# A change to a kernel

A Trainium2 kernel in raw Bass for eight cores. Each change is traced through the code before it is run; then its result is given, and at the end why.

## The inputs

From the reference program:

~~~python
kernel_name = 'mk_seq_preln_d1_jaxref_2048_41bc7e'
def setup_inputs(seed: int = 0):
    np.random.seed(seed)
    _w = jnp.asarray
    def _L0_attn_setup():
        import jax, jax.numpy as jnp
        import numpy as np
        B, S, DIM = (2, 2048, 2048)
        H, HD = (16, 128)
        WIN = 512
        ROPE_BASE = 10000.0
        INIT_STD = 0.02
        def _rope(x, cos, sin):
            x1 = x[..., 0::2]
            x2 = x[..., 1::2]
            c = cos[None, None]
            s = sin[None, None]
            r1 = x1 * c - x2 * s
            r2 = x1 * s + x2 * c
            return jnp.stack([r1, r2], axis=-1).reshape(x.shape)
        key = jax.random.key(seed)
        ks = jax.random.split(key, 5)
        x = jax.random.normal(ks[0], (B, S, DIM), dtype=jnp.float32)
        Wq = jax.random.normal(ks[1], (DIM, DIM), dtype=jnp.float32) * INIT_STD
        Wk = jax.random.normal(ks[2], (DIM, DIM), dtype=jnp.float32) * INIT_STD
        Wv = jax.random.normal(ks[3], (DIM, DIM), dtype=jnp.float32) * INIT_STD
        Wo = jax.random.normal(ks[4], (DIM, DIM), dtype=jnp.float32) * INIT_STD
        return {'x': x, 'Wq': Wq, 'Wk': Wk, 'Wv': Wv, 'Wo': Wo}
    _L0_attn_in = _L0_attn_setup()
    def _L0_ffn_setup():
        import jax, jax.numpy as jnp
        import numpy as np
        key = jax.random.key(seed)
        k1, k2, k3, k4, k5 = jax.random.split(key, 5)
        B, L, H, N = (2, 2048, 2048, 8192)
        x = jax.random.normal(k1, (B, L, H), dtype=jnp.float32)
        W0 = jax.random.normal(k2, (N, H), dtype=jnp.float32) * (1.0 / np.sqrt(H))
        bias0 = jax.random.normal(k3, (N,), dtype=jnp.float32) * 0.02
        W1 = jax.random.normal(k4, (H, N), dtype=jnp.float32) * (1.0 / np.sqrt(N))
        bias1 = jax.random.normal(k5, (H,), dtype=jnp.float32) * 0.02
        return {'x': x, 'W0': W0, 'bias0': bias0, 'W1': W1, 'bias1': bias1}
    _L0_ffn_in = _L0_ffn_setup()
    _d = {
        "L0_attn_x": _L0_attn_in["x"],
        "L0_attn_Wq": _L0_attn_in["Wq"],
        "L0_attn_Wk": _L0_attn_in["Wk"],
        "L0_attn_Wv": _L0_attn_in["Wv"],
        "L0_attn_Wo": _L0_attn_in["Wo"],
        "L0_ffn_W0": _L0_ffn_in["W0"],
        "L0_ffn_bias0": _L0_ffn_in["bias0"],
        "L0_ffn_W1": _L0_ffn_in["W1"],
        "L0_ffn_bias1": _L0_ffn_in["bias1"],
    }
    _x0 = _d["L0_attn_x"]
    _d["L0_attn_x"] = jax.random.normal(jax.random.fold_in(jax.random.key(seed), 1), (2, 8192, 2048), dtype=_x0.dtype)
    del _x0
    return _d
~~~

## The kernel

This version passes the check below. Parts that the changes do not touch are left out, as marked.

~~~python
import numpy as np
import ml_dtypes
from contextlib import ExitStack
import concourse.bass as bass
import concourse.mybir as mybir
from concourse.bass_utils import run_bass_kernel_spmd
F32 = mybir.dt.float32
BF16 = mybir.dt.bfloat16
AF = mybir.ActivationFunctionType
OP = mybir.AluOpType
BF = ml_dtypes.bfloat16
B, S, D, H, HD, WIN = 2, 8192, 2048, 16, 128, 512
TOWN = 2048
CTX = TOWN + WIN
DFF = 8192
SCALE = float(HD) ** -0.5
NEGM = -1.0e9
EPS = 1e-5
NU = 8
NT1 = CTX // 128
NT2 = TOWN // 128
NPROJ = 28 * NU
NITEM = NPROJ + 4 * NT2
NSTEP = 32 * NU
NGRP = NSTEP // 4
WR1 = 8
WR2 = 7
NKC, NVC, NQC = 6, 6, 4
# ... lines 29 to 39 left out
ITEMS = proj_items()
ITEM_AT = {it: k for k, it in enumerate(ITEMS)}
LAST_OF_BLOCK = {(u, b): max(k for k, it in enumerate(ITEMS[:NPROJ]) if it[1:3] == (u, b))
                 for u in range(NU) for b in range(5)}
ROPES = [k for k, it in enumerate(ITEMS) if it[0] in "KQ"]
# ... lines 45 to 49 left out
def step_of(i):
    u, r = divmod(i, 32)
    qb, r = divmod(r, 8)
    hh, qc = divmod(r, 4)
    return u, qb, hh, qc
def last_step(u, qb):
    return (u * 4 + qb) * 8 + 7
# ... lines 57 to 63 stand in the diff
        pos = 28 * u + 14 + r * 7 / 8
    return int(2 * pos)
def plan():
    at = {}
    for i in range(NSTEP):
# ... lines 69 to 118 stand in the diff
                ev.append(("T2", (w - 5) // 4, 0))
# ... lines 120 to 126 stand in the diff
    ev += [("F2", 1, fc) for fc in range(4)]
    return ev
PLAN = plan()
T_USE = {}
for _e in PLAN:
    if _e[0] in ("T", "T2"):
        T_USE[_e] = len(T_USE)
def evicted(k):
    if ITEMS[k][0] == "V":
        return "sVev", V_NO[k] + 1
    return "sDrel", DREL_NO[k] + 1
# ... lines 138 to 148 left out
    half, r = divmod(j, 128)
# ... lines 150 to 153 left out
    half, kind, a, q = ring2(j)
# ... lines 155 to 157 left out
def build_nc():
    nc = bass.Bass("TRN2", target_bir_lowering=False, dynamic_dma_scratch_size=16384)
    def dram_in(name, shape, dtype=F32):
        return nc.dram_tensor(name, shape, dtype, kind="ExternalInput").ap()
# ... lines 162 to 167 left out
    bias1_b = dram_in("bias1_b", [128, D])
# ... lines 169 to 172 left out
    y_sp = nc.dram_tensor("y_sp", [TOWN, D], F32, kind="Internal").ap()
# ... lines 174 to 176 left out
    def sb(name, cols, dtype, kb):
        return nc.alloc_sbuf_tensor_at(name, [128, cols], dtype, offset=base + int(kb * KB))
# ... lines 179 to 183 left out
    msk = sb("msk_s", 3200, BF16, 144)
    sneg = [sb(f"sneg{j}", 640, F32, 150.25 + 2.5 * j) for j in range(2)]
    pex = [sb(f"pex{j}", 640, BF16, 155.25 + 1.25 * j) for j in range(3)]
    pT = [sb(f"pT{j}", 3072, BF16, 159 + 5 * j) for j in range(2)]
    ost = [sb(f"ost{j}", 512, BF16, 169 + j) for j in range(2)]
    tab = [sb(f"tab{j}", 1024, F32, 172 + 4 * j) for j in range(2)]
    e2 = [sb(f"e2{j}", 512, F32, 180 + 2 * j) for j in range(2)]
# ... lines 191 to 194 left out
    lnb = [sb(f"lnb{j}", D, BF16, 160 + 4 * j) for j in range(2)]
    wo = [sb(f"wo{j}", 8192, BF16, 16 * j) for j in range(4)]
    oT = [sb("oT0", 8192, BF16, 188), sb("oT1", 8192, BF16, 64)]
    yt = [sb(f"yt{j}", D, F32, 80 + 8 * j) for j in range(3)]
    l2s = [sb(f"l2s{j}", D, BF16, 104 + 4 * j) for j in range(2)]
    ln2b = [sb(f"ln2b{j}", D, BF16, 172 + 4 * j) for j in range(2)]
# ... lines 201 to 208 stand in the diff
    stats = sb("stats", 48, F32, 204.5625)
    aggr = sb("aggr", 8, F32, 204.8125)
    nmean = sb("nmean", 4, F32, 204.875)
    rstdl = sb("rstdl", 4, F32, 204.9375)
    rstd = sb("rstd", 4, F32, 205)
    nmr = sb("nmr", 4, F32, 205.0625)
    mneg = sb("mneg", 8, F32, 205.125)
    sums = sb("sums", 8, F32, 205.1875)
    rec = sb("rec", 8, F32, 205.25)
    ctx = ExitStack()
    with ctx:
        e = ctx.enter_context
        psA = e(nc.psum_tensor("psA", [128, 1024], F32))
# ... lines 222 to 243 stand in the diff
        with nc.Block() as blk:
            @blk.gpsimd
            def _(p):
                for j in range(6 * NU):
                    u, r = divmod(j, 6)
# ... lines 249 to 262 left out
                for fc in range(4):
                    p.wait_ge(sem["sP"], LAST_OF_BLOCK[(NU - 1, fc)] + 1)
                    for q in range(4):
                        p.dma_start(wo[fc][:, q * 2048:(q + 1) * 2048],
                                    wo_r[4 * fc + q, :, :]).then_inc(sem[f"sWo{fc}"], 16)
                p.wait_ge(sem["sO"], NGRP)
                for j in range(256):
                    half, kind, a, q = ring2(j)
                    if j >= WR2:
                        name, value = ring2_end(j - WR2)
                        p.wait_ge(sem[name], value)
                    src = w0_r[a, :, :] if kind == "w0" else w1_r[16 * a + q, :, :]
                    p.dma_start(wf[j % WR2][:], src).then_inc(sem[f"sWf{j % WR2}"], 16)
            @blk.sync
            def _(s):
# ... lines 278 to 282 left out
                        if n > 0:
                            s.wait_ge(sem[f"sOst{j}"], 16 * n)
# ... lines 285 to 300 stand in the diff
                        if t >= 4:
                            s.wait_ge(sem["sLn"], t - 3)
                        s.dma_start(xb[t % 4][:], x_ctx[t * 128:(t + 1) * 128, :]
                                    ).then_inc(sem[f"sX{t % 4}"], 16)
                    elif ev[0] == "TB":
                        n = ev[1]
                        if n >= 2:
                            uo, bo = divmod(n - 2, 5)
                            lastk = max(k for k in ROPES if k <= LAST_OF_BLOCK[(uo, bo)])
                            s.wait_ge(sem["sKQ"], ROPE_NO[lastk] + 1)
# ... lines 311 to 317 stand in the diff
                        gi = ev[1]
                        u, qb, hh, _q = step_of(4 * gi)
                        h = 2 * u + hh
                        s.wait_ge(sem["sOe"], gi + 1)
                        s.dma_start(o_sp[qb, :, h * 512:(h + 1) * 512], ost[gi % 2][:]
                                    ).then_inc(sem[f"sOst{gi % 2}"], 16)
# ... lines 324 to 327 left out
                    elif ev[0] == "P" and ev[2] == 0:
                        k = ev[1]
                        w = k - NPROJ
                        if w == -4:
                            s.wait_ge(sem["sP"], LAST_OF_BLOCK[(NU - 2, 4)] + 1)
                            s.dma_start(yt[0][:], x_ctx[WIN:WIN + 128, :]
                                        ).then_inc(sem["sXy0"], 16)
                        if w == -2:
                            s.wait_ge(sem["sP"], ITEM_AT[("K", NU - 1, 4, 1)] + 1)
# ... lines 337 to 342 stand in the diff
                        if w == 8:
                            ost_done(4 * (8 * (NU - 1)) // 4 + 3)
# ... lines 345 to 349 left out
                        if w == 34:
                            ost_done(NGRP - 1)
                            s.wait_ge(sem["sP"], NPROJ + 32)
                            s.dma_start(oT[1][:], o_sp[3, :, :]).then_inc(sem["sOT1"], 16)
                        if w == 46:
                            s.wait_ge(sem["sL2s0"], 16 * 4)
                            s.wait_ge(sem["sL2s1"], 16 * 4)
# ... lines 357 to 370 stand in the diff
                    elif ev[0] == "T2" and ev[2] == 1:
                        t = ev[1]
                        s.wait_ge(sem["sTc"], T_USE[("T2", t, 1)] + 1)
                        s.dma_start(l2_sp[t // 8, :, t % 8, :], l2s[t % 2][:]
                                    ).then_inc(sem[f"sL2s{t % 2}"], 16)
                    elif ev[0] == "F1":
                        if ev[1:] == (0, 60):
# ... lines 378 to 384 stand in the diff
                        if half == 0 and fc == 0:
                            s.wait_ge(sem["sL2s0"], 16 * 8)
                            s.wait_ge(sem["sL2s1"], 16 * 8)
                            s.wait_ge(sem["sF1"], 64)
                            s.dma_start(l2T[:].rearrange("p (t f) -> p t f", t=8), l2_sp[1, :, :, :]
                                        ).then_inc(sem["sL2ld"], 16)
                        for t in range(8):
                            ei = 32 * half + 8 * fc + t
# ... lines 393 to 403 stand in the diff
                for ev in PLAN:
                    if ev[0] == "LT":
                        t = ev[1]
                        tn.wait_ge(sem["sLn"], t + 1)
                        for r, done, name in ((0, "sLTa", "sLda"), (1, "sLTb", "sLdb")):
                            if t:
                                tn.wait_ge(sem[name], t)
                            for jj in range(8):
                                ic = 8 * r + jj
                                ins = tn.transpose(
                                    psS16[:, r * 1024 + jj * 128:r * 1024 + (jj + 1) * 128],
                                    lnb[t % 2][:, ic * 128:(ic + 1) * 128], idm[:])
                            ins.then_inc(sem[done], 1)
                    elif ev[0] == "P":
                        k, half = ev[1:]
                        kind, u, b, x = ITEMS[k]
                        pb = bank(k % 4)
                        if half == 0:
                            if k >= 4:
                                name, value = evicted(k - 4)
                                tn.wait_ge(sem[name], value)
                            if kind in "KVQ":
                                if u == 0 and kind == "K" and x == 0:
                                    tn.wait_ge(sem["sLda"], 4 * (b + 1))
# ... lines 428 to 439 left out
                        if kind in "KQ":
                            w = wr[(6 * u + x + (4 if kind == "Q" else 0)) % WR1]
                            for i in range(8 * half, 8 * half + 8):
                                ins = tn.matmul(pb, w[:, i * 128:(i + 1) * 128],
                                                ln1T[b][:, i * 512:(i + 1) * 512],
# ... lines 445 to 452 stand in the diff
                                                            i * 512 + (tt + 1) * 128],
                                                w[:, (i % 8) * 256:(i % 8 + 1) * 256],
                                                start=(i == 0), stop=(i == 15))
                        else:
                            ob = oT[(u // 4) % 2]
                            for h in range(8 * half, 8 * half + 8):
                                ins = tn.matmul(pb, ob[:, h * 512 + (u % 4) * 128:
# ... lines 460 to 462 left out
                        if half == 1:
                            ins.then_inc(sem["sP"], 1)
                    elif ev[0] == "S":
                        i = ev[1]
                        u, qb, hh, qc = step_of(i)
                        if hh == 0 and qc == 0:
                            lastk = ITEM_AT[("Q", u, qb + 1, 1)]
                            tn.wait_ge(sem["sKQ"], ROPE_NO[lastk] + 1)
                        if i:
                            tn.wait_ge(sem["sTtr"], i)
                        else:
                            tn.wait_ge(sem["sLda"], NT1)
                            tn.wait_ge(sem["sLdb"], NT1)
                        qt = qc_[(4 * u + qb) % NQC][:, hh * 512 + qc * 128:hh * 512 + (qc + 1) * 128]
# ... lines 477 to 492 stand in the diff
                        n = T_USE[ev]
                        tn.wait_ge(sem["sNrm"], i + 1)
                        if n:
                            tn.wait_ge(sem["sTc"], n)
                        for j in range(5):
                            ins = tn.transpose(psT16[:, j * 128:(j + 1) * 128],
                                               pex[i % 3][:, j * 128:(j + 1) * 128], idm[:])
                        ins.then_inc(sem["sT"], 1)
                    elif ev[0] == "O":
                        gi = ev[1]
                        u, qb, hh, _q = step_of(4 * gi)
                        tn.wait_ge(sem["sTc"], T_USE[("T", 4 * gi + 3)] + 1)
                        tn.wait_ge(sem["sVev"], V_NO[ITEM_AT[("V", u, qb + 1, 1)]] + 1)
                        if gi:
                            tn.wait_ge(sem["sOe"], gi)
                        for n, jc in enumerate((3, 4, 0, 1, 2, 5, 6, 7)):
                            lo, hi = max(0, jc - 4), min(3, jc)
                            vt = vc[(5 * u + qb + jc // 4) % NVC][
                                :, (jc % 4) * 256 + hh * 128:(jc % 4) * 256 + (hh + 1) * 128]
                            off = lo * 640 + (jc - lo) * 128
                            cnt = hi - lo + 1
                            if cnt == 1:
                                src = pT[gi % 2][:, off:off + 128]
                            else:
                                src = pT[gi % 2][:, off:off + cnt * 512].rearrange(
                                    "p (q c) -> p q c", c=512)[:, :, 0:128]
                            ins = tn.matmul(psTO[:, 512 + lo * 128:512 + (hi + 1) * 128], vt, src,
                                            start=(n == 0), stop=(n == 7))
                        ins.then_inc(sem["sO"], 1)
                    elif ev[0] == "T2":
                        t, r = ev[1:]
                        n = T_USE[ev]
                        if r == 0:
                            tn.wait_ge(sem["sLa2"], t + 1)
                        tn.wait_ge(sem["sTc"], n)
                        for jj in range(8):
                            ic = 8 * r + jj
                            ins = tn.transpose(psT16[:, jj * 128:(jj + 1) * 128],
                                               ln2b[t % 2][:, ic * 128:(ic + 1) * 128], idm[:])
                        ins.then_inc(sem["sT"], 1)
                    elif ev[0] == "F1":
# ... lines 534 to 546 stand in the diff
                            tn.wait_ge(sem["sGel"], 64 * half + n - 1)
                        lv = l2T[:].rearrange("p (t i c) -> p t i c", t=8, i=16)
                        for i in range(16):
                            for c in range(2):
                                ins = tn.matmul(pp[:, c * 512:(c + 1) * 512],
# ... lines 552 to 554 left out
                        ins.then_inc(sem["sF1"], 1)
                    elif ev[0] == "F2":
                        half, fc = ev[1:]
# ... lines 558 to 560 left out
                        for t, n in F2_ORDER:
# ... lines 562 to 565 left out
                            if n == 0:
                                if fc:
                                    tn.wait_ge(sem["sFe"], 8 * fn - 8 + t + 1)
# ... lines 569 to 573 left out
                                    tn.wait_ge(sem["sFe"], 28 + t + 1)
# ... lines 575 to 579 left out
                            bk = (t + 4) % 8 if half == 0 else t
# ... lines 581 to 584 left out
                                ins.then_inc(sem["sF2"], 1)
                            elif t == 7 and n % 4 == 3 and 7 <= n < 56:
                                ins.then_inc(sem["sW1"], 1)
            @blk.scalar
            def _(sc):
                al = [0]
                def rstd_chain(t, done, src, dst, free):
# ... lines 592 to 604 left out
                    sc.wait_ge(sem["sAl"], al[0])
                    if free is not None:
                        sc.wait_ge(sem[free[0]], free[1])
                    return sc.activation(dst[:], src[:], AF.Identity, scale=rstd[:, j:j + 1],
                                         bias=nmr[:, j:j + 1])
                for ev in PLAN:
                    if ev[0] == "L":
                        t = ev[1]
                        ins = rstd_chain(t, ("sSt", t + 1), xb[t % 4], lnb[t % 2],
                                         ("sLTb", t - 1) if t >= 2 else None)
                        ins.then_inc(sem["sLn"], 1)
                    elif ev[0] == "LT":
                        t = ev[1]
                        sc.wait_ge(sem["sLTb"], t + 1)
                        dst = ln1T[t // 4][:].rearrange("p (i s) -> p i s", i=16)[
                            :, 8:16, (t % 4) * 128:(t % 4 + 1) * 128]
                        sc.copy(dst, psS16[:, 1024:2048].rearrange("p (i s) -> p i s", i=8)
                                ).then_inc(sem["sLdb"], 1)
                    elif ev[0] == "RA":
                        k = ev[1]
                        kind, u, b, x = ITEMS[k]
                        pb = bank(k % 4)
                        if kind == "Y":
                            continue
                        sc.wait_ge(sem["sP"], k + 1)
                        if kind in "KQ":
# ... lines 631 to 637 stand in the diff
                                    ).then_inc(sem["sE2"], 1)
                        else:
                            c = 5 * u + b
                            if c >= NVC:
                                uo, bo = divmod(c - NVC, 5)
                                sc.wait_ge(sem["sO"], chunk_end(uo, bo) // 4 + 1)
                            sc.copy(vc[c % NVC][:, x * 512:(x + 1) * 512], pb
                                    ).then_inc(sem["sVev"], 1)
                    elif ev[0] == "E":
                        i = ev[1]
                        sc.wait_ge(sem["sTtr"], i + 1)
                        if i >= 3:
                            sc.wait_ge(sem["sT"], T_USE[("T", i - 3)] + 1)
                        sc.activation(pex[i % 3][:], sneg[i % 2][:], AF.Exp,
# ... lines 652 to 657 stand in the diff
                        if gi >= 2:
                            sc.wait_ge(sem[f"sOst{gi % 2}"], 16 * (gi // 2))
                        sc.copy(ost[gi % 2][:], psTO[:, 512:1024]).then_inc(sem["sOe"], 1)
                    elif ev[0] == "LA":
                        t = ev[1]
                        free = ("sT", T_USE[("T2", t - 2, 1)] + 1) if t >= 2 else None
                        ins = rstd_chain(t, ("sYs", t + 1), yt[t % 3], ln2b[t % 2], free)
                        ins.then_inc(sem["sLa2"], 1)
                    elif ev[0] == "F1":
                        half, n = ev[1:]
                        if half == 0 and n == 0:
                            sc.wait_ge(sem["sB0"], 16)
                        if half == 0 and n == 40:
                            for j in range(3):
                                sc.wait_ge(sem[f"sYst{j}"], 16 * ((NT2 - 1 - j) // 3 + 1))
# ... lines 673 to 691 stand in the diff
                        j = t % 4
                        v.wait_ge(sem[f"sX{j}"], 16 * (t // 4 + 1))
                        so = (t % 2) * 24
                        for q in range(4):
                            ins = v.bn_stats(stats[:, so + 6 * q:so + 6 * q + 6],
                                             xb[j][:, q * 512:(q + 1) * 512])
                        ins.then_inc(sem["sRec"], 1)
# ... lines 699 to 704 left out
                        v.tensor_scalar(nmean[:, j:j + 1], aggr[:, 2 * j:2 * j + 1], -1.0, None,
                                        OP.mult).then_inc(sem["sSt"], 1)
                    elif ev[0] == "LT":
# ... lines 708 to 711 left out
                        v.tensor_copy(dst, psS16[:, 0:1024].rearrange("p (i s) -> p i s", i=8)
                                      ).then_inc(sem["sLda"], 1)
                    elif ev[0] == "RD":
                        k = ev[1]
                        kind, u, b, x = ITEMS[k]
                        pb = bank(k % 4)
                        if kind in "KQ":
                            r = ROPE_NO[k]
                            n = 5 * u + b
                            v.wait_ge(sem[f"sTab{n % 2}"], 16 * (n // 2 + 1))
                            v.wait_ge(sem["sE2"], r + 1)
                            v.tensor_tensor(tt1[r % 2][:], pb, tab[n % 2][:, 0:512], OP.mult
                                            ).then_inc(sem["sDrel"], 1)
                            v.tensor_tensor(tt2[r % 2][:], e2[r % 2][:], tab[n % 2][:, 512:1024],
                                            OP.mult).then_inc(sem["sRp"], 1)
# ... lines 727 to 738 left out
                            v.tensor_tensor(dst[:, x * 512:(x + 1) * 512], tt1[r % 2][:],
                                            tt2[r % 2][:], OP.add).then_inc(sem["sKQ"], 1)
                        elif kind == "Y":
                            t, fc = u, b
# ... lines 743 to 747 left out
                            v.tensor_tensor(yc, pb, yc, OP.add).then_inc(sem["sDrel"], 1)
                            v.wait_ge(sem["sDrel"], DREL_NO[k] + 1)
                            so = (t % 2) * 24
                            v.bn_stats(stats[:, so + 6 * fc:so + 6 * fc + 6], yc
                                       ).then_inc(sem["sYa"], 1)
                    elif ev[0] == "LA":
# ... lines 754 to 756 left out
                        v.wait_ge(sem["sYa"], 4 * t + 4)
                        v.bn_aggr(aggr[:, 2 * j:2 * j + 2], stats[:, so:so + 24]
                                  ).then_inc(sem["sRec"], 1)
                        nst[0] += 1
# ... lines 761 to 766 stand in the diff
                        if i == 0:
                            v.wait_ge(sem["sMsk"], 16)
                            v.wait_ge(sem["sLn"], NT1)
                        if i >= 2:
                            v.wait_ge(sem["sE"], i - 1)
                        v.wait_ge(sem["sS"], i + 1)
                        if qb == 0:
                            slab = 640 * (qc + 1)
                            sc_, mk_ = psS[:, 0:640], msk[:, slab:slab + 640]
                        else:
                            sc_ = psS[:].rearrange("p (h c) -> p h c", h=2)[:, :, 0:128]
                            mk_ = msk[:, 0:1024].rearrange("p (h c) -> p h c", h=2)[:, :, 0:128]
                        v.tensor_tensor(sc_, sc_, mk_, OP.add).then_inc(sem["sMka"], 1)
                        v.wait_ge(sem["sMka"], i + 1)
                        v.tensor_scalar(sneg[i % 2][:], psS[:, 0:640], -SCALE, 3.0e38,
                                        OP.mult, OP.min, accum_out=mneg[:, i % 8:i % 8 + 1]
                                        ).then_inc(sem["sTtr"], 1)
                    elif ev[0] == "N":
                        i = ev[1]
# ... lines 786 to 788 left out
                        nst[0] += 1
# ... lines 790 to 803 stand in the diff
                            v.wait_ge(sem[f"sL2s{t % 2}"], 16 * (t // 2))
                        v.wait_ge(sem["sT"], T_USE[ev] + 1)
                        v.tensor_copy(l2s[t % 2][:, r * 1024:(r + 1) * 1024], psT16[:, 0:1024]
# ... lines 807 to 824 stand in the diff
    wq = np.asarray(inputs["L0_attn_Wq"], dtype=np.float32)
# ... lines 826 to 847 left out
    bias1_b = np.ascontiguousarray(np.broadcast_to(b1.reshape(1, D), (128, D)))
# ... lines 849 to 861 left out
        pos = np.maximum(np.arange(r0, r0 + CTX), 0).astype(np.float32)
# ... lines 863 to 872 left out
        for qc in range(4):
# ... lines 874 to 878 left out
        msk = np.concatenate(slabs, axis=1).astype(BF)
# ... lines 880 to 892 left out
~~~

## The check

Each version is built for the chip and then run in the instruction-level simulator with its race detector on. The run must end, and the outputs must be finite and agree with the reference within bounds. A version can fail by a data race, a semaphore race, a deadlock, NaN or inf, wrong values, a read of memory that it has not written, or a refusal by the build. The simulator fills memory that was never written with NaN and refuses most reads of bytes that still belong to an earlier tile. The race detector takes semaphore waits and drains, with what follows from them, as order. Queue order serves between TensorE's matmuls and transposes, except in the row-tile case below; on another engine it does not order a compute instruction's write after an earlier compute instruction's read, whatever the distance. It also counts as data races, when nothing orders them, two engines on one PSUM bank and 32-partition quadrant, reads included; two matmuls from different row tiles of one tiling mode into one bank and quadrant; and two Pool instructions in which different Q7 cores both read or both write the same 16 partitions, the cores being counted from each operand's start partition. A wait on an engine's compute instruction covers its earlier compute instructions. Most reads of SBUF or PSUM bytes last written under another tensor's name are refused, padding included.

## Change 1, to the kernel above

~~~diff
--- before.py
+++ after.py
@@ -57,7 +57,7 @@
 def step_slot(i):
     u, r = divmod(i, 32)
     if u == 0:
-        pos = 22 + r * 6 / 8
+        pos = 23 + r * 23 / 32
     elif u == 1:
         pos = 46 + r * 6 / 8
     else:
@@ -69,50 +69,55 @@
         h = step_slot(i)
         assert h not in at
         at[h] = i
+    drain = {step_slot(NSTEP - 1) + 2 * d: NSTEP - 1 + d for d in (1, 2, 3, 4)}
     lns = {}
     for t in range(4, NT1):
         b, j = divmod(t, 4)
-        h = 2 * (LAST_OF_BLOCK[(0, b - 2)] + 1 if b > 1 else 0) + (2 * j if b == 1 else 3 * j)
-        lns.setdefault(h, []).append(("L", t))
-        lns.setdefault(h + 2, []).append(("LT", t))
+        h = 2 * (LAST_OF_BLOCK[(0, b - 2)] + 1 if b > 1 else 0) + (2 * j + 2 if b == 1 else 3 * j + 2)
+        assert h not in lns
+        lns[h] = t
     ev = [("X", t) for t in range(4)] + [("TB", 0), ("TB", 1)]
     for t in range(4):
         ev += [("L", t), ("X", t + 4)]
         if t:
             ev.append(("LT", t - 1))
-    ev.append(("LT", 3))
+    ev += [("L", 4), ("X", 8), ("LT", 3), ("L", 5), ("X", 9)]
     blocks = {2 * LAST_OF_BLOCK[(u, b)] + 2: 5 * u + b for u in range(NU) for b in range(5)}
     wo_ready = {2 * LAST_OF_BLOCK[(NU - 1, b)] + 2: b for b in range(4)}
     for h in range(2 * NITEM):
         k, half = divmod(h, 2)
         i = at.get(h)
-        for what, t in lns.get(h, ()):
-            ev.append((what, t))
-            if what == "L" and t + 4 < NT1:
-                ev.append(("X", t + 4))
-            if t == NT1 - 1 and what == "LT":
-                ev.append(("MSK", 0))
-        if i is not None:
-            ev.append(("S", i))
         if not half and k:
             ev.append(("RA", k - 1))
         if i is not None:
-            ev.append(("E", i))
+            ev += [("S", i), ("E", i)]
         if not half and k:
             ev.append(("RD", k - 1))
             if ITEMS[k - 1][0] == "Y" and ITEMS[k - 1][2] == 3:
                 ev.append(("LA", ITEMS[k - 1][1]))
+            if ITEMS[k - 1][0] == "Y" and ITEMS[k - 1][2] == 0 and ITEMS[k - 1][1]:
+                ev.append(("YB", ITEMS[k - 1][1] - 1))
+        if h in lns:
+            t = lns[h]
+            ev.append(("LT", t))
+            if t + 2 < NT1:
+                ev.append(("L", t + 2))
+                if t + 6 < NT1:
+                    ev.append(("X", t + 6))
+            if t + 2 == NT1 - 1:
+                ev.append(("MSK", 0))
         if h in blocks and blocks[h] + 2 < 5 * NU:
             ev.append(("TB", blocks[h] + 2))
         ev.append(("P", k, half))
+        if i is None:
+            i = drain.get(h)
         if i is not None:
-            ev.append(("N", i))
-            if i:
-                ev.append(("T", i - 1))
-            if i >= 2 and (i - 2) % 4 == 3:
-                ev.append(("O", (i - 2) // 4))
-            if i == NSTEP - 1:
-                ev += [("T", i), ("O", NGRP - 1)]
+            if 1 <= i <= NSTEP:
+                ev.append(("N", i - 1))
+            if 2 <= i <= NSTEP + 1:
+                ev.append(("T", i - 2))
+            if i >= 3 and (i - 3) % 4 == 3:
+                ev.append(("O", (i - 3) // 4))
         if ITEMS[k][0] == "Y" and half:
             w = k - NPROJ
             if w % 4 == 1 and w >= 5:
@@ -120,7 +125,7 @@
             if w % 4 == 2 and w >= 6:
                 ev.append(("T2", (w - 6) // 4, 1))
     ev += [("RD", NITEM - 1), ("LA", NT2 - 1), ("F1", 0, 0), ("T2", NT2 - 1, 0),
-           ("F1", 0, 1), ("T2", NT2 - 1, 1)]
+           ("F1", 0, 1), ("T2", NT2 - 1, 1), ("YB", NT2 - 1)]
     ev += [("F1", 0, n) for n in range(2, 64)]
     ev += [("F2", 0, fc) for fc in range(4)]
     ev += [("F1", 1, n) for n in range(64)]
@@ -201,8 +206,8 @@
     wf = [sb(f"wf{j}", 2048, BF16, 112 + 4 * j) for j in range(WR2)]
     l2T = sb("l2T", 8 * 2048, BF16, 140)
     g = [sb(f"g{n}", 1024, BF16, 2 * n if n < 56 else 188 + 2 * (n - 56)) for n in range(64)]
-    b1c = [sb(f"b1c{j}", 512, F32, 172 + 2 * j) for j in range(2)]
-    yb = [sb(f"yb{j}", 512, F32, 176 + 2 * j) for j in range(6)]
+    b1t = sb("b1t", D, F32, 180)
+    yb = [sb(f"yb{j}", 512, F32, 172 + 2 * j) for j in range(8)]
     idm = sb("idm_s", 128, BF16, 204)
     bias0 = sb("bias0_s", 64, F32, 204.25)
     eps_t = sb("eps_t", 1, F32, 204.5)
@@ -222,22 +227,21 @@
         psB = e(nc.psum_tensor("psB", [128, 1024], F32))
         psS = e(nc.psum_tensor("psS", [128, 1024], F32))
         psTO = e(nc.psum_tensor("psTO", [128, 1024], F32))
-        pairs = [psA, psB, psS, psTO]
+        wide = [psA, psB, psS, psTO]
         psS16 = psS.bitcast(BF16)
         psT16 = psTO.bitcast(BF16)
         def bank(n):
-            return pairs[n // 2][:, (n % 2) * 512:(n % 2) * 512 + 512]
+            return wide[n // 2][:, (n % 2) * 512:(n % 2) * 512 + 512]
         names = (["sIdm", "sB0", "sMsk", "sSt", "sAl", "sLn", "sLTa", "sLTb", "sLda", "sLdb",
                   "sP", "sVev", "sDrel", "sE2", "sRp", "sKQ", "sS", "sMka", "sTtr", "sE", "sRec",
                   "sNrm", "sT", "sTc", "sO", "sOe", "sYa", "sYs", "sLa2", "sF1", "sGel",
-                  "sF2", "sW1", "sFe", "sBd", "sL2ld"]
+                  "sF2", "sW1", "sFe", "sB1", "sYadd", "sL2ld"]
                  + [f"sX{j}" for j in range(4)] + [f"sTab{j}" for j in range(2)]
                  + [f"sWr{j}" for j in range(WR1)] + [f"sWf{j}" for j in range(WR2)]
                  + [f"sWo{j}" for j in range(4)] + [f"sOst{j}" for j in range(2)]
                  + [f"sOT{j}" for j in range(2)] + [f"sXy{j}" for j in range(3)]
                  + [f"sYst{j}" for j in range(3)] + [f"sL2s{j}" for j in range(2)]
-                 + [f"sB1c{j}" for j in range(2)] + [f"sYb{j}" for j in range(6)]
-                 + [f"sOut{j}" for j in range(6)])
+                 + [f"sYb{j}" for j in range(8)] + [f"sOut{j}" for j in range(8)])
         sem = {n: e(nc.semaphore(n)) for n in names}
         def chunk_end(u, b):
             return last_step(u, min(b, 3))
@@ -285,16 +289,11 @@
                 def load_yb(ei):
                     half, r = divmod(ei, 32)
                     fc, t = divmod(r, 8)
-                    if t == 0:
-                        if 4 * half + fc >= 2:
-                            s.wait_ge(sem["sBd"], 8 * (4 * half + fc - 1))
-                        s.dma_start(b1c[fc % 2][:], bias1_b[:, fc * 512:(fc + 1) * 512]
-                                    ).then_inc(sem[f"sB1c{fc % 2}"], 16)
-                    if ei >= 6:
-                        s.wait_ge(sem[f"sOut{ei % 6}"], 16 * (ei // 6))
+                    if ei >= 8:
+                        s.wait_ge(sem[f"sOut{t}"], 16 * (ei // 8))
                     row = (half * 8 + t) * 128
-                    s.dma_start(yb[ei % 6][:], y_sp[row:row + 128, fc * 512:(fc + 1) * 512]
-                                ).then_inc(sem[f"sYb{ei % 6}"], 16)
+                    s.dma_start(yb[t][:], y_sp[row:row + 128, fc * 512:(fc + 1) * 512]
+                                ).then_inc(sem[f"sYb{t}"], 16)
                 for ev in PLAN:
                     if ev[0] == "X":
                         t = ev[1]
@@ -311,7 +310,7 @@
                         s.dma_start(tab[n % 2][:], tab_in[n % 5, :, :]
                                     ).then_inc(sem[f"sTab{n % 2}"], 16)
                     elif ev[0] == "MSK":
-                        s.wait_ge(sem["sLn"], NT1)
+                        s.wait_ge(sem["sLn"], NT1 - 1)
                         s.dma_start(msk[:], msk_in).then_inc(sem["sMsk"], 16)
                         s.dma_start(bias0[:], bias0_t).then_inc(sem["sB0"], 16)
                     elif ev[0] == "O":
@@ -337,6 +336,8 @@
                             s.dma_start(yt[1][:], x_ctx[WIN + 128:WIN + 256, :]
                                         ).then_inc(sem["sXy1"], 16)
                         if w == 1:
+                            s.wait_ge(sem["sKQ"], len(ROPES))
+                            s.dma_start(b1t[:], bias1_b).then_inc(sem["sB1"], 16)
                             s.wait_ge(sem["sP"], NPROJ)
                             s.dma_start(yt[2][:], x_ctx[WIN + 256:WIN + 384, :]
                                         ).then_inc(sem["sXy2"], 16)
@@ -357,14 +358,13 @@
                             s.wait_ge(sem["sO"], NGRP)
                             s.dma_start(l2T[:].rearrange("p (t f) -> p t f", t=8), l2_sp[0, :, :, :]
                                         ).then_inc(sem["sL2ld"], 16)
-                    elif ev[0] == "LA":
-                        t = ev[1]
-                        s.wait_ge(sem["sYa"], 4 * t + 4)
+                    elif ev[0] == "YB":
+                        t = ev[1]
+                        s.wait_ge(sem["sYadd"], t + 1)
                         s.dma_start(y_sp[t * 128:(t + 1) * 128, :], yt[t % 3][:]
                                     ).then_inc(sem[f"sYst{t % 3}"], 16)
                         tn = t + 2
                         if 3 <= tn < NT2:
-                            s.wait_ge(sem["sLa2"], tn - 2)
                             s.wait_ge(sem[f"sYst{tn % 3}"], 16 * (tn // 3))
                             s.dma_start(yt[tn % 3][:], x_ctx[WIN + tn * 128:WIN + (tn + 1) * 128, :]
                                         ).then_inc(sem[f"sXy{tn % 3}"], 16)
@@ -378,7 +378,7 @@
                             s.wait_ge(sem["sTc"], len(T_USE))
                             for j in range(3):
                                 s.wait_ge(sem[f"sYst{j}"], 16 * ((NT2 - 1 - j) // 3 + 1))
-                            for ei in range(4):
+                            for ei in range(8):
                                 load_yb(ei)
                     elif ev[0] == "F2":
                         half, fc = ev[1:]
@@ -393,11 +393,12 @@
                             row = (half * 8 + t) * 128
                             s.wait_ge(sem["sFe"], ei + 1)
                             s.dma_start(out[row:row + 128, fc * 512:(fc + 1) * 512],
-                                        yb[ei % 6][:]).then_inc(sem[f"sOut{ei % 6}"], 16)
-                            if ei + 4 < 64:
-                                load_yb(ei + 4)
-                for j in range(6):
-                    s.wait_ge(sem[f"sOut{j}"], 16 * ((63 - j) // 6 + 1))
+                                        yb[t][:]).then_inc(sem[f"sOut{t}"], 16)
+                        if 4 * half + fc < 7:
+                            for t in range(8):
+                                load_yb(32 * half + 8 * fc + 8 + t)
+                for t in range(8):
+                    s.wait_ge(sem[f"sOut{t}"], 16 * 8)
             @blk.tensor
             def _(tn):
                 tn.wait_ge(sem["sIdm"], 16)
@@ -445,8 +446,7 @@
                                                 start=(i == 0), stop=(i == 15))
                         elif kind == "V":
                             tt = 2 * x + half
-                            pv = pairs[(k % 4) // 2][:, (k % 2) * 512 + half * 256:
-                                                     (k % 2) * 512 + half * 256 + 256]
+                            pv = pb[:, half * 256:half * 256 + 256]
                             for i in range(16):
                                 w = wr[(6 * u + 2 + i // 8) % WR1]
                                 ins = tn.matmul(pv, ln1T[b][:, i * 512 + tt * 128:
@@ -477,16 +477,11 @@
                         k0 = kc[(5 * u + qb) % NKC]
                         k1 = kc[(5 * u + qb + 1) % NKC]
                         n0 = 512 - qc * 128
-                        ins = tn.matmul(psS[:, 0:n0], qt,
-                                        k0[:, hh * 512 + qc * 128:hh * 512 + 512],
-                                        start=True, stop=True)
-                        if qc:
-                            ins = tn.matmul(psS[:, n0:512], qt,
-                                            k1[:, hh * 512:hh * 512 + qc * 128],
+                        cuts = sorted({0, n0, 512, 640})
+                        for lo, hi in zip(cuts[:-1], cuts[1:]):
+                            kt, c0 = (k0, hh * 512 + qc * 128) if lo < n0 else (k1, hh * 512 - n0)
+                            ins = tn.matmul(psS[:, lo:hi], qt, kt[:, c0 + lo:c0 + hi],
                                             start=True, stop=True)
-                        ins = tn.matmul(psS[:, 512:640], qt,
-                                        k1[:, hh * 512 + qc * 128:hh * 512 + (qc + 1) * 128],
-                                        start=True, stop=True)
                         ins.then_inc(sem["sS"], 1)
                     elif ev[0] == "T":
                         i = ev[1]
@@ -534,13 +529,15 @@
                         half, n = ev[1:]
                         j = 128 * half + n
                         tn.wait_ge(sem[f"sWf{j % WR2}"], 16 * (j // WR2 + 1))
-                        pp = pairs[2 * half + n % 2]
+                        pp = wide[2 * half + n % 2]
                         if n == 0:
                             tn.wait_ge(sem["sL2ld"], 16 * (half + 1))
-                        if half == 0 and n < 2:
-                            for k in range(NITEM - 4 + 2 * n, NITEM - 2 + 2 * n):
+                        if half == 0 and n == 0:
+                            for k in range(NITEM - 4, NITEM):
                                 name, value = evicted(k)
                                 tn.wait_ge(sem[name], value)
+                        elif half == 0 and n == 1:
+                            tn.wait_ge(sem["sLa2"], NT2)
                         elif half == 1 and n < 2:
                             tn.wait_ge(sem["sFe"], 24 + 2 * n + 2)
                         else:
@@ -631,7 +628,7 @@
                             r = ROPE_NO[k]
                             if r >= 2:
                                 sc.wait_ge(sem["sRp"], r - 1)
-                            pr = pairs[(k % 4) // 2]
+                            pr = wide[(k % 4) // 2]
                             c0 = (k % 2) * 512
                             sc.copy(e2[r % 2][0:64, :], pr[64:128, c0:c0 + 512])
                             sc.copy(e2[r % 2][64:128, :], pr[0:64, c0:c0 + 512]
@@ -652,6 +649,14 @@
                                       bias=mneg[:, i % 8:i % 8 + 1], scale=-1.0,
                                       accum_out=sums[:, i % 8:i % 8 + 1]
                                       ).then_inc(sem["sE"], 1)
+                    elif ev[0] == "T":
+                        i = ev[1]
+                        gi, qc = divmod(i, 4)
+                        if gi >= 2 and qc == 0:
+                            sc.wait_ge(sem["sO"], gi - 1)
+                        sc.wait_ge(sem["sT"], T_USE[ev] + 1)
+                        sc.copy(pT[gi % 2][:, qc * 640:(qc + 1) * 640], psT16[:, 0:640]
+                                ).then_inc(sem["sTc"], 1)
                     elif ev[0] == "O":
                         gi = ev[1]
                         sc.wait_ge(sem["sO"], gi + 1)
@@ -673,19 +678,12 @@
                             for j in range(2):
                                 sc.wait_ge(sem[f"sL2s{j}"], 16 * 8)
                         sc.wait_ge(sem["sF1"], 64 * half + n + 1)
-                        sc.activation(g[n][:], pairs[2 * half + n % 2][:], AF.Gelu,
+                        sc.activation(g[n][:], wide[2 * half + n % 2][:], AF.Gelu,
                                       bias=bias0[:, n:n + 1]).then_inc(sem["sGel"], 1)
             @blk.vector
             def _(v):
                 v.memset(eps_t[:], EPS)
                 nst = [0]
-                def b1_add(ei):
-                    half, r = divmod(ei, 32)
-                    fc = r // 8
-                    v.wait_ge(sem[f"sYb{ei % 6}"], 16 * (ei // 6 + 1))
-                    v.wait_ge(sem[f"sB1c{fc % 2}"], 16 * (2 * half + fc // 2 + 1))
-                    v.tensor_tensor(yb[ei % 6][:], yb[ei % 6][:], b1c[fc % 2][:], OP.add
-                                    ).then_inc(sem["sBd"], 1)
                 for ev in PLAN:
                     if ev[0] == "L":
                         t = ev[1]
@@ -761,6 +759,13 @@
                         v.wait_ge(sem["sRec"], nst[0])
                         v.tensor_scalar(nmean[:, j:j + 1], aggr[:, 2 * j:2 * j + 1], -1.0, None,
                                         OP.mult).then_inc(sem["sYs"], 1)
+                    elif ev[0] == "YB":
+                        t = ev[1]
+                        if t == 0:
+                            v.wait_ge(sem["sB1"], 16)
+                        v.wait_ge(sem["sLa2"], t + 1)
+                        v.tensor_tensor(yt[t % 3][:], yt[t % 3][:], b1t[:], OP.add
+                                        ).then_inc(sem["sYadd"], 1)
                     elif ev[0] == "S":
                         i = ev[1]
                         u, qb, hh, qc = step_of(i)
@@ -790,14 +795,6 @@
                         v.wait_ge(sem["sRec"], nst[0])
                         v.tensor_scalar(pex[i % 3][:], pex[i % 3][:], rec[:, c:c + 1], None,
                                         OP.mult).then_inc(sem["sNrm"], 1)
-                    elif ev[0] == "T":
-                        i = ev[1]
-                        gi, qc = divmod(i, 4)
-                        if gi >= 2 and qc == 0:
-                            v.wait_ge(sem["sO"], gi - 1)
-                        v.wait_ge(sem["sT"], T_USE[ev] + 1)
-                        v.tensor_copy(pT[gi % 2][:, qc * 640:(qc + 1) * 640], psT16[:, 0:640]
-                                      ).then_inc(sem["sTc"], 1)
                     elif ev[0] == "T2":
                         t, r = ev[1:]
                         if r == 0 and t >= 2:
@@ -807,18 +804,13 @@
                                       ).then_inc(sem["sTc"], 1)
                     elif ev[0] == "F2":
                         half, fc = ev[1:]
-                        if half == 0 and fc == 0:
-                            for ei in range(3):
-                                b1_add(ei)
                         for t in range(8):
                             ei = 32 * half + 8 * fc + t
                             bk = (t + 4) % 8 if half == 0 else t
-                            v.wait_ge(sem["sBd"], ei + 1)
+                            v.wait_ge(sem[f"sYb{t}"], 16 * (ei // 8 + 1))
                             v.wait_ge(sem["sF2"], ei + 1)
-                            v.tensor_tensor(yb[ei % 6][:], bank(bk), yb[ei % 6][:], OP.add
+                            v.tensor_tensor(yb[t][:], bank(bk), yb[t][:], OP.add
                                             ).then_inc(sem["sFe"], 1)
-                            if ei + 3 < 64:
-                                b1_add(ei + 3)
     return nc
 def _host_prep(inputs):
     x = np.asarray(inputs["L0_attn_x"], dtype=np.float32)
~~~

### Trace

1. Hunks, in order.
- `step_slot`, unit 0: pos becomes 23 + 23r/32.
- `plan`: `drain` slots. LT leads, and L runs two tiles ahead. RA now precedes S and E. N, T and O move one step later. New YB events.
- Buffers: `b1t` (8 KiB at 180) replaces `b1c`; `yb` becomes 8 × 2 KiB from 172.
- `pairs` is renamed `wide`. sB1 and sYadd come in; sBd and sB1c go.
- Sync: `load_yb` is indexed by t, MSK waits sLn at NT1−1, `b1t` loads at w == 1, and YB stores y.
- Tensor: V slice, S cuts, and waits at F1 n = 0 and 1.
- Scalar takes the T copy from vector. Vector gains YB and loses `b1_add`.

2. Slots. Unit 0 starts at 46 and ends at int(2·45.28) = 90, with stride 1.4375, so no slot repeats; unit 1 starts at 92. The last step, r = 31 of unit 7, has pos 196+14+27.125 = 237.125, slot 474. Drain slots 476, 478, 480, 482 carry i = 256 to 259: N 255 and T 254; T 255; O 63 (258−3 = 255, 255 % 4 = 3); nothing. All are below 576. Every N, T and O is emitted once.

3. Layer norm. The prelude emits L0 to L5, X0 to X9 and LT0 to LT3. Afterwards LT t at slot h is followed by L t+2 and X t+6; t = 17 emits L19, t = 13 emits X19. L t+2 writes `lnb[t%2]` after sLTb t+1, which LT t just before it gives. X t waits sLn t−3, so `xb[t%4]` is free. LT positions equal the old ones: the old 2j plus 2, and 3j plus 2. LT7 is at slot 8, emitted before that slot's P. No wait looks forward here.

4. Does MSK after sLn 19 overwrite an `xb` tile still in use? `msk` occupies 144 to 150.25 KiB. Only tile 19, in `xb[3]`, may be unread at sLn 19. The `xb` addresses are in left-out lines 191 to 194. The printed lines show no collision; `xb[0]`, `[1]` or `[2]` at 144 would be safe. Later overlays such as `sneg` and `pex` keep vector's `v.wait_ge(sem["sLn"], NT1)` at step 0. This remains an unprinted dependency.

5. Attention pipeline. Slot i runs tensor S(i), P, T(i−2), O. T(i−2) needs sNrm i−1 from N(i−2), emitted in slot i−1. E(i) writes `pex[i%3]` after sT of T(i−3), also slot i−1. O with 4gi+3 = i−3 needs the scalar T copy from slot i−1. `pT[gi%2]` is overwritten after sO ≥ gi−1, which means O(gi−2) is done. For gi = 2 that is sO 1, O(0), emitted at i = 6, before T(8) at i = 10. Vector S(i) needs sE i−1, E(i−2), already emitted. No cycle.

6. Can T on scalar and T2 on vector both raise sTc in the wrong order? T2 starts at w = 5, slot 459, while T runs until 478, so they interleave. Use n's transpose waits sTc ≥ n, and its copy waits sT ≥ n+1 before raising sTc to n+1. Each increment therefore follows the previous one through tensor. The same chain keeps tensor, scalar and vector apart on psTO bank 0. O uses bank 1. Scalar's BF16 read of PSUM is legal: the Trainium skill's PSUM page allows ScalarE any dtype on a read.

7. Rings with the later N/T/O. V chunk 6 (u 1, b 1) waits sO 2. O(1) is emitted at i = 10, slot int(2·30.19) = 60. Even the first item of unit 1's block 1 is about k = 32, RA slot 66. Chunk 9 needs O(7), at i = 34, slot 95, against block 4 starting at about k = 50, slot 102. Units 2 and up: O for chunk qb falls at 28u+22.75+7qb, against blocks starting near 28u+32+6qb; for qb = 3 that is 43.75 against 50. Item order is in left-out lines; with blocks in sequence the distances hold. Q of unit 0, qb 3 needs items up to 27; its first step has pos 40.25. These waits can all be met.

8. Score cuts. qc = 0 gives [0,512] from k0 and [512,640] from k1 columns hh·512 onward. qc = 2 gives k0 [256:512], k1 [0:256] and k1 [256:384], plus hh·512. They equal the old operands. Each piece stays in one bank and has start and stop set, so clearing the bits loses no partial sum.

9. YB. `b1t` covers 180 to 188 KiB, over `e2` and, plausibly, the rope temporaries. Its load waits sKQ for all ropes, so vector has read them; all of `b1t` is written before sB1. YB(t) is emitted after RD of tile t+1, column 0. It waits sLa2 t+1, so scalar has finished reading `yt`. LA had waited sYa 4t+4 through vector, so the earlier vector `bn_stats` reads are ordered too. LA(t)'s own free wait is T2(t−2,1) at w = 4t−2, earlier than LA at w = 4t+4. No deadlock.

10. The removed sLa2 wait on the `yt` reload: at YB(1) tile 3 goes to `yt[0]` after sYst0 ≥ 16. That store followed sYadd 1, which followed sLa2 1, so the old wait is implied. YB(15) stores tile 15, bringing sYst0 to 96, the value scalar expects at n == 40. LN2 reads y before bias1 is added, so the values match.

11. Tail. `load_yb` 0 to 7 starts at F1 (0,60) after sTc is complete (`ln2b` read) and all sYst are met (`b1t` read, since each store followed sYadd). `yb` ends at 188, where `g[56]` starts. Later loads wait sOut[t] ≥ 16·(ei//8): ei = 8 waits 16, ei = 63 waits 112. Vector waits sYb[t] 16·(ei//8+1); the final sOut is 128. One DMA per semaphore is in flight. F1 n = 0 waits for all four evictions, which covers n = 1's psB; sLa2 NT2 at n = 1 comes from LA 15, emitted earlier.

12. Semaphores number 90, below the 256 on the core, of which some are reserved. The riskiest new access is scalar's T copy beside vector's T2, closed by `tn.wait_ge(sem["sTc"], n)`. The left-out `xb` addresses under MSK leave some doubt. No fault is found in the printed lines, so a pass is forecast.

Verdict before the run: it passes the check (chance of passing: 84 in 100).

### Result

The version passed the check. It also gave the right result on a Trainium2 chip.

## Why change 1 passed

A near version failed with a data race:

~~~text
PsumBankConflict: PSUM bank conflict (core 0): DVE READ(psS) and the earlier PE WRITE(psS) both use PSUM bank 5, partitions 0-31, and nothing orders them: the earlier instruction is PE instruction #827 and engine DVE is only synchronized with PE instructions through #818.
Prior Instruction I-2382 :  PE Matmult out=[dt.float32@psS_set+896:[[1536, 128], [1, 128]]] in=[dt.bfloat16@kc0_56_set+128:[[1024, 128], [1, 128]], dt.bfloat16@qc0_68_set+128:[[1024, 128], [1, 128]]] start_tensor_calc=True stop_tensor_calc=True tile_size=(128, 128) tile_position=(0, 0) 
[cut]
~~~

From that version to this one (the hunks that bear on the fault; 8 others are left out):

~~~diff
--- before.py
+++ after.py
@@ -224,21 +224,13 @@
     with ctx:
         e = ctx.enter_context
-        with (nc.psum_tensor("psP", [128, 1536], F32) as psP,
-              nc.psum_tensor("psT", [128, 512], F32) as psT,
-              nc.psum_tensor("psS", [128, 1536], F32) as psS,
-              nc.psum_tensor("psO", [128, 512], F32) as psO):
-            psS16 = psS.bitcast(BF16)
-            psT16 = psT.bitcast(BF16)
-        wide = [e(nc.psum_tensor(f"psW{j}", [128, 1024], F32)) for j in range(4)]
+        psA = e(nc.psum_tensor("psA", [128, 1024], F32))
+        psB = e(nc.psum_tensor("psB", [128, 1024], F32))
+        psS = e(nc.psum_tensor("psS", [128, 1024], F32))
+        psTO = e(nc.psum_tensor("psTO", [128, 1024], F32))
+        wide = [psA, psB, psS, psTO]
+        psS16 = psS.bitcast(BF16)
+        psT16 = psTO.bitcast(BF16)
         def bank(n):
             return wide[n // 2][:, (n % 2) * 512:(n % 2) * 512 + 512]
-        def pbank(k):
-            return psP[:, (k % 3) * 512:(k % 3) * 512 + 512]
-        def score(i):
-            c0 = 0 if i % 2 == 0 else 896
-            return psS[:, c0:c0 + 640]
-        def pieces(i, n0):
-            cuts = sorted({0, n0, 512 if i % 2 == 0 else 128, 640})
-            return list(zip(cuts[:-1], cuts[1:]))
         names = (["sIdm", "sB0", "sMsk", "sSt", "sAl", "sLn", "sLTa", "sLTb", "sLda", "sLdb",
                   "sP", "sVev", "sDrel", "sE2", "sRp", "sKQ", "sS", "sMka", "sTtr", "sE", "sRec",
@@ -477,6 +469,6 @@
                             lastk = ITEM_AT[("Q", u, qb + 1, 1)]
                             tn.wait_ge(sem["sKQ"], ROPE_NO[lastk] + 1)
-                        if i >= 2:
-                            tn.wait_ge(sem["sTtr"], i - 1)
+                        if i:
+                            tn.wait_ge(sem["sTtr"], i)
                         else:
                             tn.wait_ge(sem["sLda"], NT1)
@@ -485,9 +477,9 @@
                         k0 = kc[(5 * u + qb) % NKC]
                         k1 = kc[(5 * u + qb + 1) % NKC]
-                        ps = score(i)
                         n0 = 512 - qc * 128
-                        for lo, hi in pieces(i, n0):
+                        cuts = sorted({0, n0, 512, 640})
+                        for lo, hi in zip(cuts[:-1], cuts[1:]):
                             kt, c0 = (k0, hh * 512 + qc * 128) if lo < n0 else (k1, hh * 512 - n0)
-                            ins = tn.matmul(ps[:, lo:hi], qt, kt[:, c0 + lo:c0 + hi],
+                            ins = tn.matmul(psS[:, lo:hi], qt, kt[:, c0 + lo:c0 + hi],
                                             start=True, stop=True)
                         ins.then_inc(sem["sS"], 1)
@@ -783,16 +776,13 @@
                             v.wait_ge(sem["sE"], i - 1)
                         v.wait_ge(sem["sS"], i + 1)
-                        ps = score(i)
                         if qb == 0:
                             slab = 640 * (qc + 1)
-                            sc_, mk_ = ps, msk[:, slab:slab + 640]
+                            sc_, mk_ = psS[:, 0:640], msk[:, slab:slab + 640]
                         else:
-                            c0 = 384 * (i % 2)
-                            sc_ = psS[:].rearrange("p (h c) -> p h c", h=3)[
-                                :, i % 2:i % 2 + 2, c0:c0 + 128]
+                            sc_ = psS[:].rearrange("p (h c) -> p h c", h=2)[:, :, 0:128]
                             mk_ = msk[:, 0:1024].rearrange("p (h c) -> p h c", h=2)[:, :, 0:128]
                         v.tensor_tensor(sc_, sc_, mk_, OP.add).then_inc(sem["sMka"], 1)
                         v.wait_ge(sem["sMka"], i + 1)
-                        v.tensor_scalar(sneg[i % 2][:], ps, -SCALE, 3.0e38,
+                        v.tensor_scalar(sneg[i % 2][:], psS[:, 0:640], -SCALE, 3.0e38,
                                         OP.mult, OP.min, accum_out=mneg[:, i % 8:i % 8 + 1]
                                         ).then_inc(sem["sTtr"], 1)
~~~

The easiest place to break is `psS`, which tensor writes and vector reads on every attention step. The change rewrites the matmul that fills it, now `tn.matmul(psS[:, lo:hi]`, and moves S in the plan. One score buffer remains. Tensor holds at `if i: tn.wait_ge(sem["sTtr"], i)`, so step i writes only after vector's `tensor_scalar` of step i−1 has finished its last read. In the other direction, `v.wait_ge(sem["sS"], i + 1)` orders the reads after the writes.

The near version put score i at column 0 or 896 of a 1536-column `psS`. An even score covers columns 0–639 and an odd one 896–1535, so both touch columns 512–1023. After `psP` (three banks) and `psT` (one), that middle bank is bank 5. Its wait was `sTtr, i - 1` for `i >= 2`, which leaves step i−1's read open. The message names a PE write at +896, 128 wide, an odd score's first piece, against a DVE read; the reader is likely the preceding even step. The columns are disjoint, but the rule goes by bank and quadrant. Both the message and the PSUM skill page state it, and that page records wrong data from such collisions on trn2.

The trace in hindsight. Step 8 came nearest to the deciding place: it checks the cuts and that each piece keeps to one bank. Neither it nor step 5 quotes the `sTtr` wait that keeps tensor off `psS` while vector reads, so the main risk passed unclosed. Step 3 also leaves out that S(0) waits `sLda` at NT1 = 20, so LT19 must be emitted before slot 46, where S comes ahead of LT; its slot rests on left-out item lines.

The result settles that, step 4's doubt over `xb` under `msk`, step 7's guessed block starts and step 9's "plausibly" for the rope temporaries: this plan ran clean. Recounts agree: slots 90, 92 and 474, drain 476 to 482, sO 2, 96 for sYst0, 90 semaphores.

To carry over. When score matmuls in PSUM are re-cut or double-buffered, map each buffer's columns to 512-column fp32 banks. If two buffers share a bank and quadrant, the writer's writes and another engine's reads of either must be ordered, even where the columns are disjoint.
